# A change to a kernel

A Trainium2 kernel in raw Bass. Each change is traced through the code before it is run; then its result is given, and at the end why.

## The inputs

From the reference program:

~~~python
kernel_name = 'mk_rec_standalone_d1_rec_r8_8570af'
_drawn_inputs = setup_inputs
def setup_inputs(seed: int=0):
    np.random.seed(seed)
    _w = jnp.asarray
    def _rec_inputs():
        import jax
        import jax.numpy as jnp
        _rk = jax.random.key(seed)
        r_x = -0.000611745 + 1.00059 * jax.random.normal(jax.random.fold_in(_rk, 1), (512, 39, 32), jnp.float32)
        return r_x
    r_x = _rec_inputs()
    def _L0_rec_setup():
        import jax, jax.numpy as jnp
        import numpy as np
        LAYER_SIZE = [200, 200, 200]
        SPLIT_HALF = True
        key = jax.random.key(seed)
        ks = jax.random.split(key, 8)
        B, F0, D = (256, 39, 32)
        field_nums = [F0]
        for i, s in enumerate(LAYER_SIZE):
            field_nums.append(s // 2 if SPLIT_HALF and i != len(LAYER_SIZE) - 1 else s)
        inp = {'x': jax.random.normal(ks[0], (B, F0, D), dtype=jnp.float32)}
        for i, s in enumerate(LAYER_SIZE):
            fan_in = field_nums[i] * F0
            scale = float(np.sqrt(6.0 / (fan_in + s)))
            inp[f'W{i}'] = jax.random.uniform(ks[1 + i], (fan_in, s), dtype=jnp.float32, minval=-scale, maxval=scale)
            inp[f'b{i}'] = jnp.zeros((s,), dtype=jnp.float32)
        return inp
    _L0_rec_all = _L0_rec_setup()
    _L0_rec_in = {k: v for k, v in _L0_rec_all.items() if k in ('W0', 'W1', 'W2', 'b0', 'b1', 'b2')}
    del _L0_rec_all
    return {'r_x': r_x, 'L0_rec_W0': _L0_rec_in['W0'], 'L0_rec_W1': _L0_rec_in['W1'], 'L0_rec_W2': _L0_rec_in['W2'], 'L0_rec_b0': _L0_rec_in['b0'], 'L0_rec_b1': _L0_rec_in['b1'], 'L0_rec_b2': _L0_rec_in['b2']}
def setup_inputs(seed=0):
    import zlib
    import numpy as np
    out = dict(_drawn_inputs(seed))
    spreads = {'L0_rec_b0': (0.0, 0.1), 'L0_rec_b1': (0.0, 0.1), 'L0_rec_b2': (0.0, 0.1)}
    factors = {}
    for name, (base, spread) in spreads.items():
        noise = np.random.default_rng([zlib.crc32(name.encode()), seed]).standard_normal(out[name].shape)
        drawn = base * np.exp(spread * noise) if base else spread * noise
        out[name] = jnp.asarray(drawn.astype(out[name].dtype))
    for name, factor in factors.items():
        out[name] = (out[name] * factor).astype(out[name].dtype)
    return out
~~~

## The kernel

This version passes the check below. Lines that stand in the diff are not repeated here, as marked.

~~~python
from contextlib import ExitStack
import concourse.bass as bass
from concourse import mybir
F32 = mybir.dt.float32
F32R = mybir.dt.float32r
ALU = mybir.AluOpType
ACT = mybir.ActivationFunctionType
P = 128
B, F, D = 512, 39, 32
# ... lines 10 to 17 stand in the diff
L0_PAIRS = (F + 1) // 2
L0_CHUNKS = -(-L0_PAIRS // SHIFTS)
XROWS = F + SHIFTS * L0_CHUNKS - 1
MAIN = 96
TAIL = HID - MAIN
CHUNKS = 31
GROUP = 8
GROUPS = 4
TAIL_M = 7
TAIL_CHUNKS = -(-F // TAIL_M)
TAIL_ROWS = TAIL_M * TAIL
ONES_ROW = MAIN + TAIL_ROWS
TAIL_AT = GROUP * (GROUPS - 1)
RING = 3
PERIOD = 2 * GROUPS + 1
OUT_AT = {0: 0, 1: HID, 2: 2 * HID}
DIRECT = {0: HID, 1: HID, 2: O}
OUT_COLS = 4 * HID
PIECES = 2
def group_chunks(g):
    return min(GROUP, CHUNKS - GROUP * g)
def first(n):
    if isinstance(n, int):
        if n == 0:
            return 2
        return PERIOD * n - 2 - max(0, n - (UNITS - 2))
    return PERIOD * n - 2
def cin_kernel(nc, r_x, W0, W1, W2, b0, b1, b2, out):
    x, w0 = r_x.tensor, W0.tensor
    xt = nc.dram_tensor("x_by_unit", [UNITS, XROWS, T], F32)
    w0c = nc.dram_tensor("w0_columns_again", [F, 2 * F, O], F32)
    w0r = nc.dram_tensor("w0_rows_again", [2 * F, F, O], F32)
    xt_t, w0c_t, w0r_t = xt.ap().tensor, w0c.ap().tensor, w0r.ap().tensor
    with ExitStack() as ctx:
        def sb(name, shape, dt=F32):
            return ctx.enter_context(nc.sbuf_tensor(name, shape, dt))
        def bank(name):
            return ctx.enter_context(nc.psum_tensor(name, [P, 512], F32))
        def sem(name):
            return ctx.enter_context(nc.semaphore(name))
        w_split = {0: sb("w_split0", [P, L0_CHUNKS, 2 * O], F32R),
                   1: sb("w_split1", [P, CHUNKS, 2 * O], F32R),
                   2: sb("w_split2", [P, CHUNKS, 2 * O], F32R)}
        xb = [sb(f"xb{i}", [P, CHUNKS, T]) for i in range(2)]
        x_left = sb("x_left", [P, T])
        x_right = sb("x_right", [P, L0_CHUNKS, T])
        hid = {l: [sb(f"hid{l}_{i}", [P, GROUPS, T]) for i in range(2)] for l in (1, 2)}
        z = [sb(f"z{i}", [P, GROUP * T]) for i in range(RING)]
        z_high = [sb(f"z_high{i}", [P, GROUP * T], F32R) for i in range(RING)]
        z_low = [sb(f"z_low{i}", [P, GROUP * T], F32R) for i in range(RING)]
        s = {0: sb("s0", [P, 2, P]), 1: sb("s1", [P, 2, P]), 2: sb("s2", [P, 2, HID])}
# ... lines 69 to 74 stand in the diff
        summed = [bank(f"summed{l}") for l in range(3)]
        xt_done = sem("xt_done")
        w0_again = [sem("w0c_done"), sem("w0r_done")]
        pairs_in = sem("pairs_in")
        xb_in = [sem(f"xb_in{g}") for g in range(GROUPS)]
        XB_COUNT = [32, 32, 32, 32]
        pairs_w_in = sem("pairs_w_in")
        w_in = [sem(f"w_in{g}") for g in range(2 * GROUPS)]
        W_COUNT = [32] * (GROUPS - 1) + [16 * (2 + TAIL_M)]
        cleared = sem("cleared")
        stage_ready = sem("stage_ready")
        ones_set = sem("ones_set")
        ones_l0 = sem("ones_l0")
        consts = sem("consts")
        consts_step = sem("consts_step")
        pair_sum = sem("pair_sum")
        w_high_done = sem("w_high_done")
        w_low_done = sem("w_low_done")
        product = sem("product")
        high = sem("high")
        low = sem("low")
        freed = sem("freed")
# ... lines 97 to 103 stand in the diff
        o_in = [sem(f"o_in{l}") for l in range(3)]
        o_out = [sem(f"o_out{l}") for l in range(3)]
        block = ctx.enter_context(nc.Block())
        stage_all = xb[1][:, :, :].rearrange("p c t -> p (c t)")
        def stage(k):
            at, n = (k % 2) * GROUP * O, group_chunks(k % GROUPS)
            return stage_all[:, at:at + n * O].rearrange("p (c o) -> p c o", o=O)
        pair_w = xb[0][:, :, :].rearrange("p c t -> p (c t)")[:, 0:L0_CHUNKS * O].rearrange("p (c o) -> p c o", o=O)
        Q = L0_CHUNKS * O
        pair_w2 = xb[0][:, :, :].rearrange("p c t -> p (c t)")[:, Q:2 * Q].rearrange("p (c o) -> p c o", o=O)
        def slot_of(number):
# ... lines 115 to 127 stand in the diff
                    sp.dma_start(x_left[at, :], bass.AP(xt_t, u * (XROWS * T), [[T, F], [1, T]])).then_inc(pairs_in, 16)
                    sp.dma_start(x_right[at, :, :],
                                 bass.AP(xt_t, u * (XROWS * T) + k * T, [[T, F], [SHIFTS * T, L0_CHUNKS], [1, T]]))\
                      .then_inc(pairs_in, 16)
            def load_xb(u, par, g):
                n = group_chunks(g)
                sp.dma_start(xb[par][0:MAIN, GROUP * g:GROUP * g + n, :].rearrange("p c t -> p (c t)"),
                             bass.AP(xt_t, u * (XROWS * T) + GROUP * g * T, [[0, MAIN], [1, n * T]])).then_inc(xb_in[g], 16)
                if g < GROUPS - 1:
                    sp.dma_start(xb[par][MAIN:P, GROUP * g:GROUP * g + n, :].rearrange("p c t -> p (c t)"),
                                 bass.AP(xt_t, u * (XROWS * T) + CHUNKS * T, [[0, P - MAIN], [1, n * T]])).then_inc(xb_in[g], 16)
                else:
                    sp.dma_start(xb[par][MAIN:ONES_ROW, TAIL_AT:TAIL_AT + TAIL_CHUNKS, :].rearrange("p c t -> p (c t)"),
                                 bass.AP(xt_t, u * (XROWS * T), [[TAIL_CHUNKS * T, TAIL_M], [0, TAIL], [1, TAIL_CHUNKS * T]]))\
                      .then_inc(xb_in[g], 16)
            def load_w(k, w, bias):
                g = k % GROUPS
                a, n = GROUP * g, group_chunks(g)
                wt, row = w.tensor, HID * O
                st = stage(k)
                sp.dma_start(st[0:MAIN, :, :], bass.AP(wt, a * row, [[O, MAIN], [row, n], [1, O]])).then_inc(w_in[k], 16)
                if g < GROUPS - 1:
                    sp.dma_start(st[MAIN:P, :, :],
                                 bass.AP(wt, CHUNKS * row + 32 * g * O, [[O, P - MAIN], [row, n], [1, O]])).then_inc(w_in[k], 16)
                else:
                    for j in range(TAIL_M):
                        n = min(TAIL_CHUNKS, F - TAIL_CHUNKS * j)
                        at = MAIN + TAIL * j
# ... lines 156 to 162 stand in the diff
            sp.dma_start(bass.AP(w0r_t, 0, [[F * O, F], [1, F * O]]), bass.AP(w0, 0, [[F * O, F], [1, F * O]])).then_inc(w0_again[1], 16)
            sp.dma_start(bass.AP(w0r_t, F * F * O, [[F * O, n2], [1, F * O]]), bass.AP(w0, 0, [[F * O, n2], [1, F * O]])).then_inc(w0_again[1], 16)
# ... lines 165 to 171 stand in the diff
            for k in range(SHIFTS):
                last = len(range(k, L0_PAIRS, SHIFTS))
                at = slice(k * F, (k + 1) * F)
                sp.dma_start(pair_w[at, 0:last, :],
                             bass.AP(w0c_t, k * O, [[(2 * F + 1) * O, F], [SHIFTS * O, last], [1, O]])).then_inc(pairs_w_in, 16)
                c = 1 if k == 0 else 0
                sp.dma_start(pair_w2[at, c:last, :],
                             bass.AP(w0r_t, (k + SHIFTS * c) * F * O, [[(F + 1) * O, F], [SHIFTS * F * O, last - c], [1, O]]))\
                  .then_inc(pairs_w_in, 16)
            sp.dma_start(pair_w[L0_ONES:L0_ROWS, 0, :], bass.AP(b0.tensor, 0, [[O, 1], [1, O]])).then_inc(pairs_w_in, 16)
# ... lines 182 to 188 stand in the diff
                sp.wait_ge(w_low_done, k)
                if k % GROUPS == GROUPS - 1:
                    sp.wait_ge(stage_ready, k // GROUPS + 1)
                load_w(k, W1 if k < GROUPS else W2, b1 if k < GROUPS else b2)
                if k == GROUPS - 1:
                    sp.wait_ge(ones_set, 1)
# ... lines 195 to 223 stand in the diff
                for g in range(GROUPS):
# ... lines 225 to 250 stand in the diff
            for l in range(3):
                pool.sem_inc(o_out[l], 16)
            nc.gpsimd.memset(ident[:, :], 0.0).then_inc(consts_step, 1)
            nc.gpsimd.memset(group_b[:, :], 1.0).then_inc(consts_step, 1)
            for l in range(2):
                nc.gpsimd.memset(s[l][:, 0, HID + TAIL_ROWS - TAIL:P], 1.0).then_inc(consts, 1)
            pool.wait_ge(consts_step, 2)
# ... lines 258 to 267 stand in the diff
                return nc.vector.memset(stage(k)[MAIN:P, :, :], 0.0)
            def low_w(k, dst, st):
                dve.wait_ge(w_high_done, k + 1)
                nc.vector.tensor_tensor(dst[:, :, O:2 * O], st, dst[:, :, 0:O].bitcast(F32), ALU.subtract).then_inc(w_low_done, 1)
            def slot_read(number):
                if not isinstance(number, int) or number >= RING:
                    dve.wait_ge(low, number - RING + 1)
            def product0(u, number, slot):
                slot_read(number)
                dve.wait_ge(pairs_in, 96 * (u + 1))
                left = x_left[0:L0_ROWS, :].unsqueeze(1).to_broadcast([L0_ROWS, L0_CHUNKS, T])
                dst = z[slot][0:L0_ROWS, 0:L0_CHUNKS * T].rearrange("p (c t) -> p c t", t=T)
                nc.vector.tensor_tensor(dst, left, x_right[0:L0_ROWS, :, :], ALU.mult).then_inc(product, 1)
            def product12(layer, u, par, g, number, slot):
                slot_read(number)
                if g == 0:
                    dve.wait_ge(hid_in[layer], u + 1)
                if layer == 1:
                    dve.wait_ge(xb_in[g], XB_COUNT[g] * (u + 1))
                n = group_chunks(g)
                left = hid[layer][par][:, g, :].unsqueeze(1).to_broadcast([P, n, T])
                dst = z[slot][:, 0:n * T].rearrange("p (c t) -> p c t", t=T)
                nc.vector.tensor_tensor(dst, left, xb[par][:, GROUP * g:GROUP * g + n, :], ALU.mult).then_inc(product, 1)
            def lows(number, slot, rows, n):
                dve.wait_ge(high, number + 1)
                nc.vector.tensor_tensor(z_low[slot][0:rows, 0:n * T], z[slot][0:rows, 0:n * T],
# ... lines 294 to 301 stand in the diff
            nc.vector.memset(pair_w2, 0.0).then_inc(cleared, 1)
            dve.wait_ge(pairs_w_in, 16 * 7)
            nc.vector.tensor_tensor(pair_w[0:L0_ROWS, :, :], pair_w[0:L0_ROWS, :, :], pair_w2[0:L0_ROWS, :, :], ALU.add)\
              .then_inc(pair_sum, 1)
            dve.wait_ge(w_high_done, 1)
            nc.vector.tensor_tensor(w_split[0][0:L0_ROWS, :, O:2 * O], pair_w[0:L0_ROWS, :, :],
                                    w_split[0][0:L0_ROWS, :, 0:O].bitcast(F32), ALU.subtract).then_inc(w_low_done, 1)
            product0(0, 0, 0)
            lows(0, 0, L0_ROWS, L0_CHUNKS)
            for k in range(2 * GROUPS):
                l, g = 1 + k // GROUPS, k % GROUPS
                low_w(1 + k, w_split[l][:, GROUP * g:GROUP * g + group_chunks(g), :], stage(k))
                if k in (1, 5):
                    dve.wait_ge(w_low_done, k + 2)
                    stage_zeros(k + 2).then_inc(stage_ready, 1)
                if k == 1:
                    dve.wait_ge(w_low_done, 1)
                    nc.vector.memset(xb[0][MAIN:P, TAIL_AT:CHUNKS, :], 1.0).then_inc(ones_set, 1)
                    product0(1, 1, 1)
                    lows(1, 1, L0_ROWS, L0_CHUNKS)
                    sums(0, 0)
                if k == 3:
# ... lines 324 to 329 stand in the diff
                if g:
                    lows(at + g - 1, slot_of(at + g - 1), P, group_chunks(g - 1))
            product0(2, at + GROUPS, slot_of(at + GROUPS))
            lows(at + 3, slot_of(at + 3), P, group_chunks(3))
# ... lines 334 to 352 stand in the diff
                    product0(n + 2, base + 4, slot(4))
                    lows(base + 3, slot(3), P, group_chunks(3))
                    q = 5
                product12(2, n - 1, 1 - par, 0, base + q, slot(q))
                if layer0:
# ... lines 358 to 363 stand in the diff
                lows(base + q + 1, slot(q + 1), P, group_chunks(1))
# ... lines 365 to 378 stand in the diff
            sums(2, UNITS - 2)
# ... lines 380 to 387 stand in the diff
                act.wait_ge(freed, number + 1)
                act.wait_ge(product, number + 1)
                nc.scalar.activation(z_high[slot][0:rows, 0:n * T], z[slot][0:rows, 0:n * T], ACT.Copy).then_inc(high, 1)
            def second_half(l, u, last):
                act.wait_ge(freed, RING + last + 1)
                nc.scalar.activation(half[l][:, :, :], acc[l][:, O:2 * O].rearrange("p (h o) -> p h o", o=HID), ACT.Copy)\
                  .then_inc(half_in[l], 1)
            def dup(l, u):
# ... lines 396 to 405 stand in the diff
                nc.scalar.activation(h[0:MAIN, :, :], turned[l][0:MAIN, 0:T].unsqueeze(1).to_broadcast([MAIN, GROUPS, T]), ACT.Relu)
                nc.scalar.activation(h[MAIN:P, GROUPS - 1, :], turned[l][MAIN:P, 0:T], ACT.Relu)
# ... lines 408 to 416 stand in the diff
            act.wait_ge(pair_sum, 1)
            high_w(w_split[0][0:L0_ROWS, :, :], pair_w[0:L0_ROWS, :, :])
            highs(0, 0, L0_ROWS, L0_CHUNKS)
            for k in range(2 * GROUPS):
                l, g = 1 + k // GROUPS, k % GROUPS
                act.wait_ge(w_in[k], W_COUNT[g])
                high_w(w_split[l][:, GROUP * g:GROUP * g + group_chunks(g), :], stage(k))
                if k == 1:
                    highs(1, 1, L0_ROWS, L0_CHUNKS)
# ... lines 426 to 442 stand in the diff
            highs(at + GROUPS, slot_of(at + GROUPS), L0_ROWS, L0_CHUNKS)
# ... lines 444 to 463 stand in the diff
                q = 4
# ... lines 465 to 502 stand in the diff
                c0, n = (0, L0_CHUNKS) if layer == 0 else (GROUP * g, group_chunks(g))
                rows, chunks = (L0_ROWS, L0_CHUNKS) if layer == 0 else (P, CHUNKS)
                a = acc[layer]
                pe.wait_ge(low, number + 1)
                for c in range(c0, c0 + n):
                    tok = slice((c - c0) * T, (c - c0 + 1) * T)
                    w = w_split[layer][0:rows, c, :]
                    nc.tensor.matmul(a[:, 0:2 * O], z_high[slot][0:rows, tok], w, start=(c == 0), stop=False, skip_group_check=True)
                    last = nc.tensor.matmul(a[:, 0:O], z_low[slot][0:rows, tok], w[:, 0:O], start=False, stop=(c == chunks - 1),
                                            skip_group_check=True)
                last.then_inc(freed, 1)
            def acc_free(l, u):
                pe.wait_ge(s_in[l], u)
            def transpose(l, u):
                pe.wait_ge(tail_dup[l], u + 1)
# ... lines 518 to 529 stand in the diff
            acc_free(0, 1)
# ... lines 531 to 556 stand in the diff
                if layer0:
                    acc_free(0, n + 2)
# ... lines 559 to 585 stand in the diff
    import numpy as _np
    import concourse.bacc as _bacc
    from concourse import mybir as _mybir
    from concourse.bass_utils import run_bass_kernel_spmd as _run
    nc = _bacc.Bacc("TRN2", target_bir_lowering=False, num_devices=1)
    arrays, args = {}, []
    for name in _INS:
        a = _np.ascontiguousarray(inputs[name])
        arrays[f"in_{name}_dram"] = a
        args.append(nc.dram_tensor(f"in_{name}_dram", a.shape, _mybir.dt.from_np(a.dtype), kind="ExternalInput").ap())
    for i, (shape, dtype) in enumerate(_OUTS):
        dt = _mybir.dt.from_np(_np.dtype(dtype))
        args.append(nc.dram_tensor(f"out_{i}_dram", shape, dt, kind="ExternalOutput").ap())
    cin_kernel(nc, *args)
    r = _run(nc, [arrays], core_ids=[0])
    return r.results[0]["out_0_dram"]
~~~

## The check

Each version is built for the chip and then run in the instruction-level simulator with its race detector on. The run must end, and the outputs must be finite and agree with the reference within bounds. A version can fail by a data race, a semaphore race, a deadlock, NaN or inf, wrong values, a read of memory that it has not written, or a refusal by the build. The simulator fills memory that was never written with NaN and refuses most reads of bytes that still belong to an earlier tile.

## Change 1, to the kernel above

~~~diff
--- before.py
+++ after.py
@@ -10,8 +10,10 @@
 O = 200
 HID = 100
 T = P
-BT = T // D
 UNITS = B * D // T
+QUARTERS = 4
+STEPS = D // QUARTERS
+BT = T // STEPS
 SHIFTS = 3
 L0_ONES = SHIFTS * F
 L0_ROWS = L0_ONES + 1
@@ -69,6 +71,7 @@
         half = {l: sb(f"half{l}", [P, 2, HID]) for l in range(3)}
         ident = sb("ident", [P, P])
         group_b = sb("group_b", [P, BT])
+        direct = {l: sb(f"direct{l}", [P, DIRECT[l]]) for l in range(3)}
         o_row = {l: sb(f"o_row{l}", [BT, DIRECT[l]]) for l in range(3)}
         acc = {l: bank(f"acc{l}") for l in range(3)}
         turned = [bank(f"turned{l}") for l in range(2)]
@@ -97,7 +100,7 @@
         half_in = [sem(f"half_in{l}") for l in range(3)]
         s_in = [sem(f"s_in{l}") for l in range(3)]
         tail_dup = [sem(f"tail_dup{l}") for l in range(2)]
-        relu_done = [sem(f"relu_done{l}") for l in range(3)]
+        direct_in = [sem(f"direct_in{l}") for l in range(3)]
         turned_in = [sem(f"turned_in{l}") for l in range(2)]
         hid_in = {1: sem("hid1_in"), 2: sem("hid2_in")}
         direct_summed = [sem(f"direct_summed{l}") for l in range(3)]
@@ -115,13 +118,13 @@
             return number % RING
         @block.sync
         def _(sp):
-            def turn_x(u):
+            def turn_x(rows, q):
                 n2 = XROWS - F
-                src = [[D, F], [F * D, BT], [1, D]]
-                dst = [[T, F], [D, BT], [1, D]]
-                sp.dma_start(bass.AP(xt_t, u * (XROWS * T), dst), bass.AP(x, u * (BT * F * D), src)).then_inc(xt_done, 16)
-                sp.dma_start(bass.AP(xt_t, u * (XROWS * T) + F * T, [[T, n2]] + dst[1:]),
-                             bass.AP(x, u * (BT * F * D), [[D, n2]] + src[1:])).then_inc(xt_done, 16)
+                src = [[D, F], [F * D, BT], [1, STEPS]]
+                dst = [[T, F], [STEPS, BT], [1, STEPS]]
+                to, at = rows * (QUARTERS * XROWS * T) + q * (XROWS * T), rows * (BT * F * D) + q * STEPS
+                sp.dma_start(bass.AP(xt_t, to, dst), bass.AP(x, at, src)).then_inc(xt_done, 16)
+                sp.dma_start(bass.AP(xt_t, to + F * T, [[T, n2]] + dst[1:]), bass.AP(x, at, [[D, n2]] + src[1:])).then_inc(xt_done, 16)
             def load_pairs(u):
                 for k in range(SHIFTS):
                     at = slice(k * F, (k + 1) * F)
@@ -156,7 +159,7 @@
                         sp.dma_start(st[at:at + TAIL, 0:n, :],
                                      bass.AP(wt, TAIL_CHUNKS * j * row + MAIN * O, [[O, TAIL], [row, n], [1, O]])).then_inc(w_in[k], 16)
                     sp.dma_start(st[ONES_ROW:ONES_ROW + 1, 0, :], bass.AP(bias.tensor, 0, [[O, 1], [1, O]])).then_inc(w_in[k], 16)
-            turn_x(0)
+            turn_x(0, 0)
             n2 = XROWS - F
             sp.dma_start(bass.AP(w0c_t, 0, [[2 * F * O, F], [1, F * O]]), bass.AP(w0, 0, [[F * O, F], [1, F * O]])).then_inc(w0_again[0], 16)
             sp.dma_start(bass.AP(w0c_t, F * O, [[2 * F * O, F], [1, n2 * O]]), bass.AP(w0, 0, [[F * O, F], [1, n2 * O]])).then_inc(w0_again[0], 16)
@@ -165,7 +168,7 @@
             sp.wait_ge(xt_done, 32)
             sp.wait_ge(ones_l0, 2)
             load_pairs(0)
-            turn_x(1)
+            turn_x(0, 1)
             sp.wait_ge(cleared, 2)
             sp.wait_ge(w0_again[0], 32)
             sp.wait_ge(w0_again[1], 32)
@@ -182,7 +185,7 @@
             load_w(0, W1, b1)
             load_w(1, W1, b1)
             sp.wait_ge(xt_done, 64)
-            turn_x(2)
+            turn_x(0, 2)
             sp.wait_ge(product, 1)
             load_pairs(1)
             for k in range(2, 2 * GROUPS):
@@ -195,29 +198,31 @@
                     for g in range(GROUPS):
                         load_xb(0, 0, g)
             sp.wait_ge(xt_done, 96)
-            turn_x(3)
+            turn_x(0, 3)
             sp.wait_ge(xt_done, 128)
-            turn_x(4)
+            turn_x(1, 0)
             sp.wait_ge(product, 2)
             load_pairs(2)
             sp.wait_ge(ones_set, 2)
             for g in range(GROUPS):
                 sp.wait_ge(xb_in[g], XB_COUNT[g])
                 load_xb(1, 1, g)
-            def send(l, u):
-                sp.wait_ge(o_in[l], u + 1)
-                sp.dma_start(bass.AP(out.tensor, u * (BT * OUT_COLS) + OUT_AT[l], [[OUT_COLS, BT], [1, DIRECT[l]]]), o_row[l][:, :])\
+            def send(l, rows):
+                sp.wait_ge(o_in[l], rows + 1)
+                sp.dma_start(bass.AP(out.tensor, rows * (BT * OUT_COLS) + OUT_AT[l], [[OUT_COLS, BT], [1, DIRECT[l]]]), o_row[l][:, :])\
                   .then_inc(o_out[l], 16)
-            def period(n, par, layer0=True, pairs=True, turn=True, ahead=True, send2=True, send0=True):
+            def period(m, j, layer0=True, pairs=True, turn=True, ahead=True):
+                n, par = m * QUARTERS + j, j % 2
                 at = first(n)
                 at2 = at + GROUPS + (1 if layer0 else 0)
                 if pairs:
                     sp.wait_ge(xt_done, 32 * (n + 4))
                 if turn:
-                    turn_x(n + 4)
-                send(1, n - 1)
-                if send0:
-                    send(0, n + 1)
+                    turn_x(m + 1, j)
+                if j == 0:
+                    send(1, m - 1)
+                if j == 2 and layer0:
+                    send(0, m)
                 if pairs:
                     sp.wait_ge(product, at + GROUPS + 1)
                     load_pairs(n + 3)
@@ -225,26 +230,26 @@
                     if ahead:
                         sp.wait_ge(product, at2 + g + 1)
                         load_xb(n + 1, 1 - par, g)
-                if send2:
-                    send(2, n - 2)
-            send(0, 0)
-            send(0, 1)
+                if j == 1 and not (isinstance(m, int) and m == 0):
+                    send(2, m - 1)
             sp.wait_ge(xt_done, 160)
             sp.wait_ge(product, first(0) + GROUPS + 1)
             load_pairs(3)
-            period(1, 1, send2=False)
-            with sp.Fori(0, (UNITS - 6) // 2) as i:
-                period(2 * i + 2, 0)
-                period(2 * i + 3, 1)
-            period(UNITS - 4, 0, turn=False)
-            period(UNITS - 3, 1, pairs=False, turn=False)
-            period(UNITS - 2, 0, layer0=False, pairs=False, turn=False)
-            period(UNITS - 1, 1, layer0=False, pairs=False, turn=False, ahead=False, send0=False)
-            send(1, UNITS - 1)
-            send(2, UNITS - 2)
-            send(2, UNITS - 1)
+            for j in range(1, QUARTERS):
+                period(0, j)
+            with sp.Fori(0, UNITS // QUARTERS - 2) as i:
+                for j in range(QUARTERS):
+                    period(i + 1, j)
+            last = UNITS // QUARTERS - 1
+            period(last, 0, turn=False)
+            period(last, 1, pairs=False, turn=False)
+            period(last, 2, layer0=False, pairs=False, turn=False)
+            period(last, 3, layer0=False, pairs=False, turn=False, ahead=False)
+            send(0, last)
+            send(1, last)
+            send(2, last)
             for l in range(3):
-                sp.wait_ge(o_out[l], 16 * (UNITS + 1))
+                sp.wait_ge(o_out[l], 16 * (UNITS // QUARTERS + 1))
         @block.gpsimd
         def _(pool):
             pool.sem_inc(freed, RING)
@@ -258,10 +263,10 @@
             nc.gpsimd.affine_select(out=ident[:, :], in_=ident[:, :], compare_op=ALU.not_equal, fill=1.0,
                                     base=0, pattern=[[-1, P]], channel_multiplier=1).then_inc(consts, 1)
             nc.gpsimd.affine_select(out=group_b[:, :], in_=group_b[:, :], compare_op=ALU.is_ge, fill=0.0,
-                                    base=0, pattern=[[-D, BT]], channel_multiplier=1).then_inc(consts_step, 1)
+                                    base=0, pattern=[[-STEPS, BT]], channel_multiplier=1).then_inc(consts_step, 1)
             pool.wait_ge(consts_step, 3)
             nc.gpsimd.affine_select(out=group_b[:, :], in_=group_b[:, :], compare_op=ALU.is_ge, fill=0.0,
-                                    base=D - 1, pattern=[[D, BT]], channel_multiplier=-1).then_inc(consts, 1)
+                                    base=STEPS - 1, pattern=[[STEPS, BT]], channel_multiplier=-1).then_inc(consts, 1)
         @block.vector
         def _(dve):
             def stage_zeros(k):
@@ -294,8 +299,21 @@
                                         z_high[slot][0:rows, 0:n * T].bitcast(F32), ALU.subtract).then_inc(low, 1)
             def sums(l, u):
                 dve.wait_ge(half_in[l], u + 1)
+                if not (isinstance(u, int) and u == 0):
+                    dve.wait_ge(direct_in[l], u)
                 nc.vector.tensor_tensor(s[l][:, :, 0:HID], acc[l][:, 0:O].rearrange("p (h o) -> p h o", o=HID), half[l][:, :, :], ALU.add)\
                   .then_inc(s_in[l], 1)
+            def directs(l, rows, q):
+                u = rows * QUARTERS + q
+                part = s[l][:, 1, 0:HID] if l < 2 else s[l][:, :, :].rearrange("p h o -> p (h o)")
+                dve.wait_ge(s_in[l], u + 1)
+                if q == 0:
+                    if not (isinstance(rows, int) and rows == 0):
+                        dve.wait_ge(direct_summed[l], rows)
+                    nc.vector.tensor_scalar(direct[l][:, :], part, 0.0, None, ALU.max).then_inc(direct_in[l], 1)
+                else:
+                    dve.wait_ge(direct_in[l], u)
+                    nc.vector.scalar_tensor_tensor(direct[l][:, :], part, 0.0, direct[l][:, :], ALU.max, ALU.add).then_inc(direct_in[l], 1)
             nc.vector.memset(x_left[MAIN:P, :], 1.0).then_inc(ones_l0, 1)
             nc.vector.memset(x_right[MAIN:P, :, :], 1.0).then_inc(ones_l0, 1)
             nc.vector.memset(pair_w, 0.0).then_inc(cleared, 1)
@@ -324,6 +342,8 @@
                     sums(0, 1)
             dve.wait_ge(w_low_done, 1 + 2 * GROUPS)
             nc.vector.memset(xb[1][MAIN:P, TAIL_AT:CHUNKS, :], 1.0).then_inc(ones_set, 1)
+            directs(0, 0, 0)
+            directs(0, 0, 1)
             at = first(0)
             for g in range(GROUPS):
                 product12(1, 0, 0, g, at + g, slot_of(at + g))
@@ -334,19 +354,24 @@
             lows(at + 4, slot_of(at + 4), L0_ROWS, L0_CHUNKS)
             sums(1, 0)
             sums(0, 2)
-            def period(n, par, base, sl, layer0=True, sum2=True, last_low=True):
+            directs(1, 0, 0)
+            directs(0, 0, 2)
+            def period(m, j, base, sl, layer0=True, before0=True, before2=True, last_low=True):
+                n, par = m * QUARTERS + j, j % 2
                 def slot(p):
                     return (sl + p) % RING
                 product12(1, n, par, 0, base, slot(0))
                 if last_low:
                     lows(base - 1, slot(-1), P, group_chunks(3))
+                if before0 and last_low:
+                    directs(0, m + (j + 1) // QUARTERS, (j + 1) % QUARTERS)
                 product12(1, n, par, 1, base + 1, slot(1))
                 lows(base, slot(0), P, group_chunks(0))
                 product12(1, n, par, 2, base + 2, slot(2))
                 lows(base + 1, slot(1), P, group_chunks(1))
                 product12(1, n, par, 3, base + 3, slot(3))
                 lows(base + 2, slot(2), P, group_chunks(2))
-                if sum2:
+                if before2:
                     sums(2, n - 2)
                 q = 4
                 if layer0:
@@ -358,6 +383,8 @@
                     lows(base + 4, slot(4), L0_ROWS, L0_CHUNKS)
                 else:
                     lows(base + 3, slot(3), P, group_chunks(3))
+                if before2:
+                    directs(2, m - (1 if j < 2 else 0), (j - 2) % QUARTERS)
                 product12(2, n - 1, 1 - par, 1, base + q + 1, slot(q + 1))
                 lows(base + q, slot(q), P, group_chunks(0))
                 product12(2, n - 1, 1 - par, 2, base + q + 2, slot(q + 2))
@@ -365,14 +392,19 @@
                 sums(1, n)
                 product12(2, n - 1, 1 - par, 3, base + q + 3, slot(q + 3))
                 lows(base + q + 2, slot(q + 2), P, group_chunks(2))
+                directs(1, m, j)
                 if layer0:
                     sums(0, n + 2)
-            period(1, 1, first(1), first(1) % RING, sum2=False, last_low=False)
-            with dve.Fori(0, (UNITS - 4) // 2) as i:
-                period(2 * i + 2, 0, first(2 * i + 2), first(2) % RING)
-                period(2 * i + 3, 1, first(2 * i + 3), first(3) % RING)
-            for n in (UNITS - 2, UNITS - 1):
-                period(n, n % 2, first(n), first(n) % RING, layer0=False)
+            period(0, 1, first(1), first(1) % RING, before2=False, last_low=False)
+            period(0, 2, first(2), first(2) % RING)
+            period(0, 3, first(3), first(3) % RING)
+            with dve.Fori(0, UNITS // QUARTERS - 2) as i:
+                for j in range(QUARTERS):
+                    period(i + 1, j, first(i * QUARTERS + (QUARTERS + j)), first(j + QUARTERS) % RING)
+            last = UNITS // QUARTERS - 1
+            for j in range(QUARTERS):
+                n = last * QUARTERS + j
+                period(last, j, first(n), first(n) % RING, layer0=j < 2, before0=j < 3)
             at = first(UNITS)
             lows(at - 1, slot_of(at - 1), P, group_chunks(3))
             product12(2, UNITS - 1, 1, 0, at, slot_of(at))
@@ -380,8 +412,10 @@
             for g in range(1, GROUPS):
                 product12(2, UNITS - 1, 1, g, at + g, slot_of(at + g))
                 lows(at + g - 1, slot_of(at + g - 1), P, group_chunks(g - 1))
+            directs(2, last, 2)
             lows(at + 3, slot_of(at + 3), P, group_chunks(3))
             sums(2, UNITS - 1)
+            directs(2, last, 3)
         @block.scalar
         def _(act):
             def highs(number, slot, rows, n):
@@ -396,10 +430,6 @@
                 act.wait_ge(s_in[l], u + 1)
                 nc.scalar.activation(s[l][:, 0, HID:HID + TAIL_ROWS - TAIL].rearrange("p (j q) -> p j q", q=TAIL),
                                      s[l][:, 0, MAIN:HID].unsqueeze(1).to_broadcast([P, TAIL_M - 1, TAIL]), ACT.Copy).then_inc(tail_dup[l], 1)
-            def relu(l, u):
-                act.wait_ge(s_in[l], u + 1)
-                part = s[l][:, 1, 0:HID] if l < 2 else s[l][:, :, :]
-                nc.scalar.activation(part, part, ACT.Relu).then_inc(relu_done[l], 1)
             def hidden(l, u, par):
                 h = hid[l + 1][par]
                 act.wait_ge(turned_in[l], u + 1)
@@ -408,9 +438,9 @@
                 for g in range(GROUPS - 1):
                     last = nc.scalar.activation(h[MAIN:P, g, :], turned[l][32 * g:32 * (g + 1), 0:T], ACT.Relu)
                 last.then_inc(hid_in[l + 1], 1)
-            def results(l, u):
-                act.wait_ge(direct_summed[l], u + 1)
-                act.wait_ge(o_out[l], 16 * (u + 1))
+            def results(l, rows):
+                act.wait_ge(direct_summed[l], rows + 1)
+                act.wait_ge(o_out[l], 16 * (rows + 1))
                 nc.scalar.activation(o_row[l][:, :], summed[l][0:BT, 0:DIRECT[l]], ACT.Copy).then_inc(o_in[l], 1)
             def high_w(dst, st):
                 nc.scalar.activation(dst[:, :, 0:O], st, ACT.Copy).then_inc(w_high_done, 1)
@@ -426,17 +456,13 @@
                     second_half(0, 0, 0)
                     act.wait_ge(consts, 4)
                     dup(0, 0)
-                    relu(0, 0)
                 if k == 3:
                     hidden(0, 0, 0)
-                    results(0, 0)
                     second_half(0, 1, 1)
                 if k == 5:
                     dup(0, 1)
-                    relu(0, 1)
                 if k == 7:
                     hidden(0, 1, 1)
-                    results(0, 1)
             at = first(0)
             for g in range(GROUPS):
                 highs(at + g, slot_of(at + g), P, group_chunks(g))
@@ -444,20 +470,20 @@
             second_half(1, 0, at + 3)
             second_half(0, 2, at + 4)
             dup(1, 0)
-            relu(1, 0)
-            def period(n, par, base, sl, layer0=True, before0=True, before2=True):
+            def period(m, j, base, sl, layer0=True, before0=True, before2=True):
+                n, par = m * QUARTERS + j, j % 2
                 def slot(p):
                     return (sl + p) % RING
                 highs(base, slot(0), P, group_chunks(0))
                 if before0:
                     dup(0, n + 1)
-                    relu(0, n + 1)
                 highs(base + 1, slot(1), P, group_chunks(1))
                 hidden(1, n - 1, 1 - par)
                 highs(base + 2, slot(2), P, group_chunks(2))
                 if before2:
                     second_half(2, n - 2, base - 1)
-                results(1, n - 1)
+                if j == 0:
+                    results(1, m - 1)
                 highs(base + 3, slot(3), P, group_chunks(3))
                 if before0:
                     hidden(0, n + 1, 1 - par)
@@ -465,38 +491,36 @@
                 if layer0:
                     highs(base + 4, slot(4), L0_ROWS, L0_CHUNKS)
                     q = 5
-                if before2:
-                    relu(2, n - 2)
-                if before0:
-                    results(0, n + 1)
+                if j == 2:
+                    results(0, m)
                 highs(base + q, slot(q), P, group_chunks(0))
                 highs(base + q + 1, slot(q + 1), P, group_chunks(1))
                 second_half(1, n, base + 3)
                 highs(base + q + 2, slot(q + 2), P, group_chunks(2))
                 if layer0:
                     second_half(0, n + 2, base + 4)
-                if before2:
-                    results(2, n - 2)
+                if before2 and j == 1:
+                    results(2, m - 1)
                 highs(base + q + 3, slot(q + 3), P, group_chunks(3))
                 dup(1, n)
-                relu(1, n)
-            period(1, 1, first(1), first(1) % RING, before2=False)
-            with act.Fori(0, (UNITS - 4) // 2) as i:
-                period(2 * i + 2, 0, first(2 * i + 2), first(2) % RING)
-                period(2 * i + 3, 1, first(2 * i + 3), first(3) % RING)
-            period(UNITS - 2, 0, first(UNITS - 2), first(UNITS - 2) % RING, layer0=False)
-            period(UNITS - 1, 1, first(UNITS - 1), first(UNITS - 1) % RING, layer0=False, before0=False)
+            period(0, 1, first(1), first(1) % RING, before2=False)
+            period(0, 2, first(2), first(2) % RING)
+            period(0, 3, first(3), first(3) % RING)
+            with act.Fori(0, UNITS // QUARTERS - 2) as i:
+                for j in range(QUARTERS):
+                    period(i + 1, j, first(i * QUARTERS + (QUARTERS + j)), first(j + QUARTERS) % RING)
+            last = UNITS // QUARTERS - 1
+            for j in range(QUARTERS):
+                n = last * QUARTERS + j
+                period(last, j, first(n), first(n) % RING, layer0=j < 2, before0=j < 3)
             at = first(UNITS)
             hidden(1, UNITS - 1, 1)
             second_half(2, UNITS - 2, at - 1)
             for g in range(GROUPS):
                 highs(at + g, slot_of(at + g), P, group_chunks(g))
-            results(1, UNITS - 1)
-            relu(2, UNITS - 2)
-            results(2, UNITS - 2)
+            results(1, last)
             second_half(2, UNITS - 1, at + 3)
-            relu(2, UNITS - 1)
-            results(2, UNITS - 1)
+            results(2, last)
         @block.tensor
         def _(pe):
             def multiply(layer, number, slot, g=0):
@@ -518,12 +542,11 @@
                 if not (isinstance(u, int) and u == 0):
                     pe.wait_ge(hid_in[l + 1], u)
                 nc.tensor.transpose(turned[l][:, 0:T], s[l][:, 0, :], ident[:, :]).then_inc(turned_in[l], 1)
-            def sum_over_d(l, u):
-                pe.wait_ge(relu_done[l], u + 1)
-                if not (isinstance(u, int) and u == 0):
-                    pe.wait_ge(o_in[l], u)
-                part = s[l][:, 1, 0:HID] if l < 2 else s[l][:, :, :].rearrange("p h o -> p (h o)")
-                nc.tensor.matmul(summed[l][0:BT, 0:DIRECT[l]], group_b[:, :], part, start=True, stop=True,
+            def sum_over_d(l, rows):
+                pe.wait_ge(direct_in[l], rows * QUARTERS + QUARTERS)
+                if not (isinstance(rows, int) and rows == 0):
+                    pe.wait_ge(o_in[l], rows)
+                nc.tensor.matmul(summed[l][0:BT, 0:DIRECT[l]], group_b[:, :], direct[l][:, :], start=True, stop=True,
                                  skip_group_check=True).then_inc(direct_summed[l], 1)
             pe.wait_ge(w_low_done, 1)
             multiply(0, 0, 0)
@@ -531,26 +554,26 @@
             multiply(0, 1, 1)
             pe.wait_ge(consts, 4)
             transpose(0, 0)
-            sum_over_d(0, 0)
             transpose(0, 1)
-            sum_over_d(0, 1)
             pe.wait_ge(w_low_done, 1 + 2 * GROUPS)
             at = first(0)
             for g in range(GROUPS):
                 multiply(1, at + g, slot_of(at + g), g)
             acc_free(0, 2)
             multiply(0, at + GROUPS, slot_of(at + GROUPS))
-            def period(n, base, sl, layer0=True, before0=True, before2=True):
+            def period(m, j, base, sl, layer0=True, before0=True, before2=True):
+                n = m * QUARTERS + j
                 def slot(p):
                     return (sl + p) % RING
                 acc_free(1, n)
                 multiply(1, base, slot(0), 0)
                 if before0:
                     transpose(0, n + 1)
-                sum_over_d(1, n - 1)
+                if j == 0:
+                    sum_over_d(1, m - 1)
                 multiply(1, base + 1, slot(1), 1)
-                if before0:
-                    sum_over_d(0, n + 1)
+                if j == 2:
+                    sum_over_d(0, m)
                 multiply(1, base + 2, slot(2), 2)
                 multiply(1, base + 3, slot(3), 3)
                 q = 4
@@ -559,27 +582,31 @@
                     multiply(0, base + 4, slot(4))
                     q = 5
                 if before2:
-                    sum_over_d(2, n - 2)
                     acc_free(2, n - 1)
                 multiply(2, base + q, slot(q), 0)
+                if before2 and j == 1:
+                    sum_over_d(2, m - 1)
                 multiply(2, base + q + 1, slot(q + 1), 1)
                 multiply(2, base + q + 2, slot(q + 2), 2)
                 multiply(2, base + q + 3, slot(q + 3), 3)
                 transpose(1, n)
             transpose(1, 0)
-            period(1, first(1), first(1) % RING, before2=False)
-            with pe.Fori(0, (UNITS - 4) // 2) as i:
-                period(2 * i + 2, first(2 * i + 2), first(2) % RING)
-                period(2 * i + 3, first(2 * i + 3), first(3) % RING)
-            period(UNITS - 2, first(UNITS - 2), first(UNITS - 2) % RING, layer0=False)
-            period(UNITS - 1, first(UNITS - 1), first(UNITS - 1) % RING, layer0=False, before0=False)
-            sum_over_d(1, UNITS - 1)
+            period(0, 1, first(1), first(1) % RING, before2=False)
+            period(0, 2, first(2), first(2) % RING)
+            period(0, 3, first(3), first(3) % RING)
+            with pe.Fori(0, UNITS // QUARTERS - 2) as i:
+                for j in range(QUARTERS):
+                    period(i + 1, j, first(i * QUARTERS + (QUARTERS + j)), first(j + QUARTERS) % RING)
+            last = UNITS // QUARTERS - 1
+            for j in range(QUARTERS):
+                n = last * QUARTERS + j
+                period(last, j, first(n), first(n) % RING, layer0=j < 2, before0=j < 3)
+            sum_over_d(1, last)
             at = first(UNITS)
             acc_free(2, UNITS - 1)
             for g in range(GROUPS):
                 multiply(2, at + g, slot_of(at + g), g)
-            sum_over_d(2, UNITS - 2)
-            sum_over_d(2, UNITS - 1)
+            sum_over_d(2, last)
 _INS = ["r_x", "L0_rec_W0", "L0_rec_W1", "L0_rec_W2", "L0_rec_b0", "L0_rec_b1", "L0_rec_b2"]
 _OUTS = [((B, OUT_COLS), "float32")]
 def kernel(**inputs):
~~~

### Trace

**Step 1. The diff in order.**
- Constants: QUARTERS = 4, STEPS = 8, BT becomes 16. UNITS stays 512·32/128 = 128.
- Buffers: new `direct[l]`; `group_b` becomes [128, 16]; `o_row` has 16 partitions.
- Semaphores: `relu_done` goes and `direct_in` comes.
- sync: `turn_x(rows, q)`, `send(l, rows)`, and period and its loops recast by (m, j).
- gpsimd: `group_b` bands are 8 wide.
- vector: `sums` gains a wait on `direct_in`; new `directs`; calls to it in prologue, periods and tail.
- scalar: `relu` is removed; `results` runs once per row group.
- tensor: `sum_over_d` reads `direct[l]`, once per row group.

**Step 2. Does `turn_x` still fill each unit?** For rows = 1, q = 0, `to` = 4·XROWS·T, the base of unit 4, and `at` = 16·F·D, batch 16. Destination `[[128, 39],[8, 16],[1, 8]]` fills 128 columns per row, with column = 8·batch + step. The source reads 8 of the 32 steps at `q * STEPS`. The prologue turns units 0 to 4. `turn_x(m + 1, j)` turns unit n + 4, so period(0, 1) turns 5 and period(30, 3) turns 127. `xt_done` then reaches 128·32 = 4096, equal to the wait 32·(124 + 4) in period(31, 0). The counts agree.

**Step 3. Space and the band matrix.** Bytes per partition: w_split 11200 + 49600 + 49600, xb 31744, x_left and x_right 4096, hid 8192, z, z_high and z_low 36864, s 2848, half 2400, ident 512, group_b 64, direct 1600, o_row 1600. The total is 200320, against about 208 KiB (212992) that the Trainium skill gives as usable. It fits. `group_b` keeps p − 8b ≥ 0 and 7 − p + 8b ≥ 0, which is 8 partitions per column and matches column = 8·batch + step.

**Step 4. Operands of `directs`.** For l < 2, `part` is `s[l][:, 1, 0:HID]`, [128, 100], and `direct[l]` is [128, 100]. For l = 2 the view is [128, 200] against [128, 200]. Everything is fp32 in SBUF starting at partition 0, so both SBUF inputs share a quadrant and the Trainium skill's hang condition for two SBUF inputs does not arise. `scalar_tensor_tensor` computes max(part, 0) + direct, elementwise in place; q = 0 writes first through `tensor_scalar`. Read after write is covered by `dve.wait_ge(s_in[l], u + 1)` and `dve.wait_ge(direct_in[l], u)`.

**Step 5. Can `sums(l, u)` overwrite `s[l]` before its readers end?** Readers are `directs` (vector), `dup` (scalar) and `transpose` (tensor). The new lines in `sums` cover the first:
`if not (isinstance(u, int) and u == 0):`
`dve.wait_ge(direct_in[l], u)`.
`half_in` covers the others, because `second_half(0, 1, 1)` follows `hidden(0, 0, 0)`, which waits on `turned_in`. As protection the wait is right. It also means that vector's own `directs` for unit u − 1 must be issued before `sums` for unit u, since nothing else increments `direct_in`. Each call site needs that order.

**Step 6. Layer 0 call sites on vector, in program order.** In the `for k` loop:
- k = 1: `product0(1, 1, 1)`, `lows(1, 1, ...)`, `sums(0, 0)`. Here u = 0, so there is no `direct_in` wait. It needs only `half_in[0]` ≥ 1, from `second_half(0, 0, 0)`.
- k = 3: `if k == 3:` then `sums(0, 1)`. Here u = 1 is an int and not 0, so `dve.wait_ge(direct_in[0], 1)` is issued.
- After the loop: `dve.wait_ge(w_low_done, 1 + 2 * GROUPS)`, the memset of `xb[1]`, and only then `directs(0, 0, 0)` and `directs(0, 0, 1)`.

Is any call to `directs` hidden between `sums(0, 0)` and `sums(0, 1)`? The omitted lines 324 to 329 stand in the diff and begin with `sums(0, 1)` itself; `if k == 3:` is printed directly before them. None is hidden.

**Step 7. Could anything else raise `direct_in[0]`?** The name appears in its declaration, in the wait in `sums`, in `directs` (two `.then_inc(direct_in[l], 1)` and one wait), and in the wait of `sum_over_d`. The gpsimd block's preloads are `pool.sem_inc(freed, RING)` and `pool.sem_inc(o_out[l], 16)`. So the semaphore is 0 when vector reaches `sums(0, 1)`, and the only instruction that could make it 1 stands later in vector's own stream. The Trainium skill describes each engine as having one instruction stream and the VectorE queue as strict FIFO, so `directs(0, 0, 0)` cannot pass the blocked wait. Vector stops for good at k = 3.

**Step 8. What the others do then.** `s_in[0]` stays at 1. Scalar passes `hidden(0, 0, 0)` and `second_half(0, 1, 1)`, and `high_w` goes on until its stage data run out: `load_w(k)` for later k waits on `w_low_done`, and `low_w` for k ≥ 4 is behind the block. `dup(0, 1)` would need `s_in[0]` ≥ 2. Tensor halts at `transpose(0, 1)` on `tail_dup[0]` ≥ 2. Sync halts at `sp.wait_ge(w_low_done, k)`. No queue can release vector.

**Step 9. Remaining sites, briefly.** After the prologue the order is right. `directs(0, 0, 1)` precedes `sums(0, 2)`, and `directs(0, 0, 2)` follows it. In period n, `directs(0, ...)` takes unit n + 1 before `sums(0, n + 2)`. `directs(1, m, j)` ends period n before `sums(1, n + 1)`. `directs(2, ...)` takes unit n − 2: at j = 1 that is row m − 1, quarter 3, and `sum_over_d(2, m - 1)` comes later in that period. The last trips give `sums(2, 126)`, `directs(2, 31, 2)`, `sums(2, 127)`, `directs(2, 31, 3)`.

`o_out` ends at 16 + 32·16 = 16·33, as the final wait asks. `send(0, m)` at j = 2 needs only scalar work of the same period, whose loads were issued a period earlier. No second cycle appears.

**Step 10. Could another failure come first?** Up to k = 3 vector runs the old work plus `sums(0, 0)`. The removed `relu(0, 0)` wrote only `s[0][:, 1, 0:HID]`, which `transpose` does not read; it reads `s[0][:, 0, :]`, written by `sums`, `dup` and the memset of ones. The removed `results(0, 0)` also waited on `direct_summed`, but the matmul it guarded has gone too. `direct` is not read before the stop. No race or unwritten read shows in that stretch.

**Step 11. Forecast.** The one certain fault, on every schedule, is vector waiting at `sums(0, 1)` for `direct_in[0]` ≥ 1, an increment that only its own later `directs(0, 0, 0)` makes. It comes in the prologue, before any output is sent. The run is expected to stall.

Verdict before the run: it deadlocks (chance of passing: 3 in 100).

### Result

The version deadlocked.

~~~text
DeadlockException: Deadlock detected!
simulate(): machine quiescent with 21 timeline(s) still parked — deadlock:
  core 0 I-122: parked on SemWait { wait: SyncWait { sync_type: semaphore, id: 125, ant_name: Some("w_low_done"), wait_mode: sem_ge_imm, wait_value: Some(6), wait_reg: None }, receive_overhead_ns: 0 }
  core 0 I-1614: parked on SemWait { wait: SyncWait { sync_type: semaphore, id: 133, ant_name: Some("s_in0"), wait_mode: sem_ge_imm, wait_value: Some(2), wait_reg: None }, receive_overhead_ns: 8 }
  core 0 I-2361: parked on SemWait { wait: SyncWait { sync_type: semaphore, id: 136, ant_name: Some("tail_dup0"), wait_mode: sem_ge_imm, wait_value: Some(2), wait_reg: None }, receive_overhead_ns: 12 }
  core 0 I-4340: parked on SemWait { wait: SyncWait { sync_type: semaphore, id: 96, ant_name: Some("barrier_Pool_Activation_PE_DVE_SP_gather"), wait_mode: sem_ge_imm, wait_value: Some(4), wait_reg: None }, receive_overhead_ns: 8 }
[cut]
~~~

## Trying a fix

Steps 6 to 8 found this fault. The message's `s_in0` at 2 is scalar's `dup(0, 1)`, `tail_dup0` at 2 is tensor's `transpose(0, 1)`, and `w_low_done` at 6 is sync's k = 6 wait. Vector's own `direct_in` wait is not in the part shown; the message is cut.

~~~diff
--- before.py
+++ after.py
@@ -340,8 +340,8 @@
                     sums(0, 0)
                 if k == 3:
+                    directs(0, 0, 0)
                     sums(0, 1)
             dve.wait_ge(w_low_done, 1 + 2 * GROUPS)
             nc.vector.memset(xb[1][MAIN:P, TAIL_AT:CHUNKS, :], 1.0).then_inc(ones_set, 1)
-            directs(0, 0, 0)
             directs(0, 0, 1)
             at = first(0)
~~~

`directs(0, 0, 0)` needs only `s_in[0]` at 1, which `sums(0, 0)` gives at k = 1; it then supplies the increment that `sums(0, 1)` awaits. Each unit is still added once, so `direct_in[0]` keeps its totals. The other call sites already have this order, and layer 2's `half` stays guarded through `acc_free` and `freed`. The risk is a later fault hidden by the prologue stall; the periods, sends and tail recount cleanly. Chance of passing: 88 in 100.

The patched version passed the check.

The pass confirms that nothing the prologue stall hid fails the check; the patched version was not run on a chip. The patch cures the fault: each layer 0 unit keeps its one `directs` call, and only the first moves ahead of `sums(0, 1)`. It gives up no part of the change, but `sums(0, 1)` now stands behind that call in vector's stream.

## Why change 1 failed

The deciding rule is that an engine cannot pass a wait whose only increment stands later in its own stream. It comes from the code, together with the strict FIFO queue and the one instruction stream per engine that step 7 cites. Before the change `sums` had no `direct_in` wait. A chip would hang too; not run.

The trace in hindsight. The forecast was right, and by the right cause; steps 6 and 7 decided it.

Step 8 is loose in one place: scalar's "`high_w` goes on until its stage data run out". Sync issues `load_w(4)` and `load_w(5)`, since `w_low_done` reaches 5. Scalar therefore does `high_w` for k = 4 and 5 and stops at `dup(0, 1)` in k = 5.

Step 10 says that vector runs "the old work plus `sums(0, 0)`", but the earlier kernel already has `sums(0, 0)` at k = 1, so up to the stop vector runs only old work. Step 9's "needs only scalar work of the same period" is too narrow: `results(0, m)` waits in turn on tensor's `sum_over_d(0, m)`, and that on vector's `directs` of the same period. Step 9's "In period n, `directs(0, ...)` takes unit n + 1" does not hold for `period(0, 1)`, where `last_low=False` skips the call; the prologue's `directs(0, 0, 2)` takes unit 2 there, still before `sums(0, 3)`. None of these slips touches the verdict.

The patched version settles the later call sites of step 9 as far as the simulator goes. No second fault was named, and none showed.

To carry over. When a change adds a wait to a helper and the matching increment sits in another helper on the same engine, list that engine's calls in program order, prologue included, and check that each increment is issued before the wait that needs it.
